# A change to a kernel

A Trainium2 kernel in raw Bass. Each change is traced through the code before it is run; then its result is given, and at the end why.

## The kernel

This version passes the check below. Parts that the changes do not touch are left out, as marked.

~~~python
from contextlib import ExitStack
import concourse.bass as bass
from concourse import mybir
ALU = mybir.AluOpType
ACT = mybir.ActivationFunctionType
AX_X = mybir.AxisListType.X
F32 = mybir.dt.float32
BF16 = mybir.dt.bfloat16
I32 = mybir.dt.int32
DVE_ENGINE = mybir.EngineType.DVE
PE_ENGINE = mybir.EngineType.PE
ACT_ENGINE = mybir.EngineType.Activation
SP_ENGINE = mybir.EngineType.SP
P = 128
TILES = 4
GE = TILES * P
SG = 4
SE = SG * GE
W = 64
EPS = 1e-5
NEWTON = 3
NEWTON_START = 0x5f375a86
RSTD_STEPS = 3 + 3 * NEWTON
ROOT_BY = 8.0 / 3.0
BT = 4
XCH = 2
RING = 4
PAIR = 2
PE2 = PAIR * GE
EF_LAG, MSG_LAG, H_LAG, SUM_LAG, ADD_LAG, SUPER_LAG = 1, 2, 3, 3, 4, 6
RAW, RAW_BEFORE = 8, 4
ORDER = [0, 2, 1, 3]
SRC_AT = 7
W1, IDS = W + 1, 13
PART = (6, PAIR * TILES - 6)
CLOSE_FROM = 20
SPARE = range(8, 10)
FETCH_ROWS, FETCH_STEPS = 16, 8
FETCHED = list(range(14, 103, FETCH_STEPS))
ACT_ROWS, ACT_STEPS, ACT_FROM = 12, 11, 6
ACT_FETCHED = [p + (p in FETCHED) for p in range(ACT_FROM + ACT_STEPS, 102, ACT_STEPS)]
def gnn_kernel(nc, x, src, dst, edge_attr, edge_weight, We1, be1, We2, be2, Wt, bt, Wn1, bn1, Wn2, bn2, out):
    N, C = x.shape
    E, F = edge_attr.shape
    SUPERS = 1 + E // SE
    G = SUPERS * SG
    SHARED = SUPERS * SE - E
    PAIRS = G // PAIR
    BODY = 4
    SLOTS = PAIR * BODY
    TURNS = SUPERS // 2
    FIRST_TURN = -(-(SPARE.stop + MSG_LAG) // BODY)
    SPAN_TABLES = 4
    SUFFIX_STEPS = next(n for n in range(16) if 1 << n >= SUPERS)
    STEPS = PAIRS + SUPER_LAG - 1
    ROWS = [P, G - P]
    BN = BT * P
    FULL = N // BN
    LAST = N - FULL * BN
    BLOCKS = [(P, BT)] * FULL + [(LAST, 1)]
    CHUNKS = FULL // XCH
    JOBS = BLOCKS + [(P, BT)] * RAW_BEFORE
    ZERO = -(-(N + W) // len(BLOCKS))
    assert C == P and F == 64 and E % SE and SUPERS % 2 == 0 and P < G <= 2 * P
    assert FULL % XCH == 0 and 0 < LAST <= P and 0 < SHARED <= GE
    assert TILES * C == BT * C and BT * C == BN and RAW == 2 * SG == SLOTS and RAW_BEFORE == SG
    table = nc.dram_tensor("node_table", (N, C), F32).ap()
    spans_dram = nc.dram_tensor("spans_dram", (G, 2), I32).ap()
    with ExitStack() as ctx:
        def sb(name, shape, dt=F32):
            return ctx.enter_context(nc.sbuf_tensor(name, shape, dt))
        def psum(name, shape):
            return ctx.enter_context(nc.psum_tensor(name, shape, F32))
        def sem(name):
            return ctx.enter_context(nc.semaphore(name))
# ... lines 76 to 84 left out
        bn2_all = sb("bn2_all", [P, C])
        x_sb = sb("x_sb", [P, len(BLOCKS), BT * C])
        staged_own = sb("staged_own", [P, 3, BT * C])
        raw_own = sb("raw_own", [P, RAW - RAW_BEFORE, GE])
# ... lines 89 to 189 left out
            def __init__(self, name, rows, n, at, free, bank, sums, counts, y, x_at):
                self.rows, self.bank, self.sums, self.counts, self.y, self.x_at = rows, bank, sums, counts, y, x_at
                self.at = at
                self.stats = sb(f"{name}_stats", [rows, n, 6])
                self.y_ps, self.y_ready, self.stats_ready, self.moments_ready = (
                    sem(f"{name}_{what}") for what in ("y_ps", "y_ready", "stats_ready", "moments_ready"))
                self.rstd_step, self.shift_ready, self.y_done = (
                    sem(f"{name}_{what}") for what in ("rstd_step", "shift_ready", "y_done"))
                self.free = free
        def tiled(a):
            return a.rearrange("p (t c) -> p t c", c=C)
# ... lines 201 to 206 left out
        def by_block(a):
            return a[0:FULL * BN].rearrange("(b p t) c -> p b (t c)", p=P, t=BT), a[FULL * BN:N]
# ... lines 209 to 211 left out
        def wait(eng, semaphore, value):
            if not (isinstance(value, int) and value <= 0):
                eng.wait_ge(semaphore, value)
        def wait_table(eng):
            for r, n in enumerate((RING, RING, len(BLOCKS) - 2 * RING)):
                eng.wait_ge(table_out[r], 16 * n)
        def live(i, k, lag):
            return not isinstance(i, int) or 0 <= i * BODY + k - lag < PAIRS
        def upto(n):
            return min(n, PAIRS) if isinstance(n, int) else n
        def super_at(i, k):
            return i * 2 + (k - SUPER_LAG) // 2
        def super_live(i, k):
            return k % 2 == 0 and (not isinstance(i, int) or 0 <= super_at(i, k) < SUPERS)
        def super_place(k):
            return (k - SUPER_LAG) * PAIR % SLOTS
        checked = {}
        def straight_line(eng, step, finish):
            for s in range(STEPS):
                if s == BODY:
                    eng.wait_ge(spans_ready, SPAN_TABLES)
                    eng.nop(nofuse=True)
                step(s // BODY, s % BODY)
                finish(s // BODY, s % BODY)
# ... lines 236 to 268 left out
        STAGE, TILE, Y, SCALE, ROWS_AT = 0, 1, 3, 0, 1
        def count_blocks(eng, name):
            blocks = eng.alloc_register(name)
            eng.reg_mov(blocks, 0)
            return blocks
        def lowest_of(engine, i):
            return nc.values_load(lowest[0:1, bass.ds(i * 2 - 2, 1)], engines=(engine,), min_val=0, max_val=N - 1)
        def finish_one(eng, blocks, low, work, last):
            b = eng.snap(blocks, min_val=0, max_val=FULL)
            with eng.If(low - b * BN >= BN):
                work(eng.snap(blocks, min_val=0, max_val=FULL - 1))
                if last:
                    eng.reg_add(blocks, blocks, 1)
        def widest_of(engine, m):
            return nc.values_load(widest[0:1, bass.ds(m, 1)], engines=(engine,), min_val=0, max_val=N - 1)
        def span_of(engine, g):
            return (nc.values_load(spans[0:1, bass.ds(g, 1), 0], engines=(engine,), min_val=0, max_val=N - 1),
                    nc.values_load(spans[0:1, bass.ds(g, 1), 1], engines=(engine,), min_val=0, max_val=N - 1))
        def least_of(engine, g):
            return nc.values_load_multi_w_load_instructions(
                spans[0:1, bass.ds(g, PAIR), 0], engines=(engine,), min_val=0, max_val=N - 1,
                skip_runtime_bounds_check_because="the least of the group's nodes, which the inputs bound")[1]
        def numbers_of(engine, p, parts):
            g = p * PAIR + PAIR - 1
            return nc.values_load_multi_w_load_instructions(
                src_rows[g % P:g % P + 1, g // P, :].rearrange("a (j p) -> a j p", j=TILES)
                [:, ORDER[TILES - 1], parts.start:parts.stop], engines=(engine,), min_val=0, max_val=N - 1,
                skip_runtime_bounds_check_because="the edge's source node, which the inputs bound")[1]
        def rows_of(p):
            if p in SPARE:
                return raw_own[:, (p - SPARE.start) * PAIR:(p - SPARE.start + 1) * PAIR, :]
            at = (p if p < SPARE.start else p - len(SPARE)) % BODY * PAIR
            return gathered[:, at:at + PAIR, :]
        def landing(p, part):
            if p in SPARE:
                return spare_in[p - SPARE.start][part], 16 * PART[part]
            n = p if p < SPARE.start else p - len(SPARE)
            return gather_in[n % BODY][part], n // BODY * (16 * PART[part])
        def added_for(p):
            if p >= CLOSE_FROM:
                return p - 1
            if p in SPARE:
                return RAW_BEFORE // PAIR + p - SPARE.start + 1
            return max(p - (BODY - 1) - (len(SPARE) if p < SPARE.stop + BODY else 0), 0)
        def by_group(a):
            return [a[E - SE:E].rearrange("(g e) -> g e", e=GE),
                    a[0:(P - SG) * GE].rearrange("(g e) -> g e", e=GE),
                    a[(P - SG) * GE:(G - SG) * GE].rearrange("(g e) -> g e", e=GE)]
        col, row = "(c a) -> c a", "(a c) -> a c"
        loads_first = [(wn1[:, :, :], Wn1.rearrange("(a k) c -> k a c", k=P)),
                       (bn1_all[:, :], bn1.rearrange(row, a=1).to_broadcast([P, C]))]
        loads_act = [(we1[0:F, :], We1), (we1[F:2 * F, :], We1), (be1_c[:, :], be1.rearrange(col, a=1)),
                     (we2[:, :], We2)]
        loads_sp = [(bt_c[:, :], bt.rearrange(col, a=1)), (wt_c[:, :], Wt.rearrange("a c -> c a")),
                    (be2_c[:, :], be2.rearrange(col, a=1))]
        loads_late = [(wn2[:, :], Wn2), (bn2_all[:, :], bn2.rearrange(row, a=1).to_broadcast([P, C]))]
        N_WEIGHTS = len(loads_act) + len(loads_sp)
        @block.sync
        def _(sp):
            def load_x(c):
                sp.dma_start(x_sb[:, c * XCH:(c + 1) * XCH, :],
                             x_blocks[:, c * XCH:(c + 1) * XCH, :]).then_inc(x_in[c], 16)
            def load_rows(tile, a, landed):
                last, first, second = by_group(a)
                for to, of in ((tile[0:SG, 0, :], last), (tile[SG:P, 0, :], first), (tile[0:ROWS[1], 1, :], second)):
                    sp.dma_start(to, of).then_inc(landed, 16)
            def edges_of(n):
                return (E - SE if n < 2 else (n // 2 - 1) * SE) + n % 2 * PE2
            def load_edges(n):
                of = edge_attr[bass.ds(edges_of(n), PE2), :]
                to = ea[n // 2 % 2][:, n % 2 * PAIR:(n % 2 + 1) * PAIR, :]
                if n < RAW // PAIR:
                    sp.dma_start(to, of.rearrange("(g p j) f -> p g (j f)", p=P, j=TILES)).then_inc(ea_in[n % BODY], 16)
                else:
                    sp.dma_start(to.rearrange("p g (j f) -> p (g j) f", j=TILES),
                                 of.rearrange("(t p) f -> p t f", p=P)).then_inc(ea_in[n % BODY], 16)
            def load_weights_of(n):
                sp.dma_start(ew[n // 2 % 2][:, n % 2 * PAIR:(n % 2 + 1) * PAIR, :].rearrange("p g e -> p (g e)"),
                             edge_weight[bass.ds(edges_of(n), PE2)].rearrange("(a e) -> a e", a=1).to_broadcast([P, PE2]))\
                    .then_inc(ew_in[n % BODY], 16)
            def load_raw_e(n, a, b):
                part = src[E - SE:E] if a < SG else src[0:SE]
                sp.dma_start(raw_e[:, a:b, :], part.rearrange("(g p j) -> p g j", p=P, j=TILES)
                             [:, a % SG:(b - 1) % SG + 1, :]).then_inc(raw_e_in[n], 16)
# ... lines 353 to 361 left out
            load_rows(dst_rows, dst, dst_in)
            for to, of in loads_sp:
                sp.dma_start(to, of).then_inc(weights_in, 16)
            for b, (rows, n) in enumerate(BLOCKS):
                sp.wait_ge(table_ready, b + 1)
                sp.dma_start(table_blocks[:, b, :] if b < FULL else table_last,
                             table_sb[b][0:rows, 0:n * C]).then_inc(table_out[min(b // RING, 2)], 16)
                if b == RING:
                    load_edges(0)
                    load_edges(1)
            load_weights_of(0)
            load_weights_of(1)
            sp.wait_ge(span_ready, 2)
            for r in range(2):
                sp.dma_start(spans_dram[r * P:r * P + ROWS[r], :], span_i[0:ROWS[r], r, :]).then_inc(span_out, 16)
            load_edges(2)
            load_edges(3)
            sp.wait_ge(span_out, 32)
            sp.dma_start(spans[:, :, :], spans_dram.rearrange("(a g) k -> a g k", a=1)).then_inc(spans_in, 16)
            for to, of in loads_late:
                sp.dma_start(to, of).then_inc(late_in, 16)
            load_weights_of(2)
            load_weights_of(3)
            def fetch_rows(n):
                f, at = divmod(n - (FETCHED[0] - FETCH_STEPS + 4), FETCH_STEPS)
                if not 0 <= f < len(FETCHED) or at * FETCH_ROWS >= P:
                    return
                if f == 0 and at == 0:
                    wait_table(sp)
                if at == 0 and f > 1:
                    sp.wait_ge(placed, f - 1)
                parts = range(at * FETCH_ROWS, min((at + 1) * FETCH_ROWS, P))
                rows = numbers_of(SP_ENGINE, FETCHED[f], parts)
                for part, row in zip(parts, rows):
                    sp.dma_start(fetched[part:part + 1, f % 2, :], table[bass.ds(row, 1), :])\
                        .then_inc(rows_in[f % 2], 16)
            for n in range(BODY, PAIRS):
                sp.wait_ge(eaT_ps, n - BODY + 1)
                load_edges(n)
                if n == BODY:
                    sp.wait_ge(src_in, 48)
                fetch_rows(n)
                sp.wait_ge(tw_ready, n - BODY + 1)
                load_weights_of(n)
            for n in range(PAIRS, FETCHED[-1] + 4):
                fetch_rows(n)
            sp.wait_ge(last.y_done, 1)
            sp.dma_start(out_last, x_sb[0:LAST, FULL, 0:C]).then_inc(y_out, 16)
        @block.gpsimd
        def _(pool):
            pool.memset(ident[:, :], 0.0).then_inc(ident_ready, 1)
            pool.wait_ge(ident_ready, 1)
            pool.affine_select(out=ident[:, :], in_=ident[:, :], compare_op=ALU.not_equal, fill=1.0,
                               base=0, pattern=[[-1, P]], channel_multiplier=1).then_inc(ident_ready, 1)
            pool.iota(window_ids[:, :], pattern=[[1, W]], base=0, channel_multiplier=0,
                      allow_small_or_imprecise_dtypes=True).then_inc(window_ids_ready, 1)
# ... lines 418 to 421 left out
            def gather_rows(to, rows, index, landed, by=16):
                pool.indirect_dma_start(to, None, rows, bass.IndirectOffsetOnAxis(index, 0)).then_inc(landed, by)
# ... lines 424 to 430 left out
            for p in range(RAW // PAIR, PAIRS):
# ... lines 432 to 434 left out
                for q in range(PAIR):
                    for t in range(TILES):
                        if p in FETCHED + ACT_FETCHED and q * TILES + t == PAIR * TILES - 1:
                            continue
                        if p < PAIRS - 1:
# ... lines 440 to 442 left out
                        gather_rows(rows_of(p)[:, q, t * C:(t + 1) * C], table,
                                    src_e[:, p * PAIR + q, t:t + 1], landed,
                                    32 if p in FETCHED + ACT_FETCHED and q * TILES + t == PAIR * TILES - 2 else 16)
        @block.scalar
        def _(act):
# ... lines 448 to 453 left out
            def zero_counts(b):
                at = slice(b * ZERO, min(N + W, (b + 1) * ZERO))
                nc.scalar.activation(counts[:, at], zero_c[:, :].to_broadcast([P, at.stop - at.start]), ACT.Copy)\
                    .then_inc(tables_zero, 1)
            for b, (rows, n) in enumerate(JOBS):
                act.wait_ge(xT_ps, b + 1)
                wait(act, table_ps, b - (RING - 1))
                nc.scalar.activation(xT[:, b % RING, 0:n, 0:rows],
                                     xT_banks[b % 2].rearrange("p (t n) -> p t n", t=BT)[:, 0:n, 0:rows],
                                     ACT.Copy).then_inc(xT_ready, 1)
                if b < len(BLOCKS):
                    zero_counts(b)
            act.wait_ge(weights_in, 16 * N_WEIGHTS)
            blocks = count_blocks(act, "act_blocks")
            act_staged = count_blocks(act, "act_staged")
            def copy_sums(g, k):
                act.wait_ge(sum_ps, g + 1)
                nc.scalar.activation(found[:, k % BODY, :, 0, :], pair_sums, ACT.Copy).then_inc(sums_ready, 1)
            def place_rows(p):
                act.wait_ge(pre_ready, p - (BODY - 1))
                to = rows_of(p)[:, PAIR - 1, (TILES - 1) * C:TILES * C]
                if p in FETCHED:
                    f = FETCHED.index(p)
                    act.wait_ge(rows_in[f % 2], (f // 2 + 1) * (16 * P))
                    nc.scalar.activation(to, fetched[:, f % 2, :], ACT.Copy).then_inc(placed, 1)
                else:
                    f = ACT_FETCHED.index(p)
                    act.wait_ge(act_rows_in[f % 2], (f // 2 + 1) * (16 * P))
                    nc.scalar.activation(to, act_fetched[:, f % 2, :], ACT.Copy).then_inc(act_placed, 1)
            def fetch_rows(s):
                f, at = divmod(s - ACT_FROM, ACT_STEPS)
                if not 0 <= f < len(ACT_FETCHED) or at * ACT_ROWS >= P:
                    return
                if f == 0 and at == 0:
                    act.wait_ge(src_in, 48)
                    wait_table(act)
                if at == 0 and f > 1:
                    act.wait_ge(act_placed, f - 1)
                parts = range(at * ACT_ROWS, min((at + 1) * ACT_ROWS, P))
                rows = numbers_of(ACT_ENGINE, ACT_FETCHED[f], parts)
                for part, row in zip(parts, rows):
                    act.dma_start(act_fetched[part:part + 1, f % 2, :], table[bass.ds(row, 1), :])\
                        .then_inc(act_rows_in[f % 2], 16)
            def relu(at):
                return nc.scalar.activation(at, at, ACT.Relu)
            def last_step(at):
                copy_sums(PAIRS - 2, PAIRS - 2)
                act.wait_ge(last_pre, 1)
                relu(h[:, at, :]).then_inc(last_h, 1)
                for t in range(TILES):
                    act.wait_ge(last_pre, 2 + t)
                    relu(h[:, at + 1, t * C:(t + 1) * C]).then_inc(last_h, 1)
            def copy_raw(n):
                act.wait_ge(raw_xT_ps, n + 1)
                nc.scalar.activation(raw_xT, raw_bank, ACT.Copy).then_inc(raw_xT_ready, 1)
            def step(i, k):
                s = i * BODY + k
                if s >= PAIRS + 2:
                    if s == PAIRS + 2:
                        last_step((PAIRS - 1) % BODY * PAIR)
                    return
                if live(i, k, ADD_LAG):
                    copy_sums(s - ADD_LAG, k - ADD_LAG)
                if TILE < k <= TILE + BT // 2 and 1 <= i < TURNS:
                    finish_one(act, blocks, low["now"], lambda b: copy_tiles((k - TILE - 1) * 2), False)
                if live(i, k, H_LAG):
                    g = s - H_LAG
                    at = g % BODY * PAIR
                    act.wait_ge(pre_ready, g + 1)
                    relu(h[:, at:at + PAIR, :].rearrange("p q e -> p (q e)")).then_inc(h_ready, 1)
                if s - 1 in FETCHED + ACT_FETCHED:
                    place_rows(s - 1)
                if live(i, k, 0):
                    act.wait_ge(eaT_ps, s + 1)
                    if s > BODY:
# ... lines 529 to 535 left out
                if s == 1:
                    act.wait_ge(table_out[1], 16 * RING)
                if live(i, k, 0):
                    if s < BODY:
                        for n in ([], [0], [1], [2, 3])[s]:
# ... lines 541 to 548 left out
            def weigh(s):
# ... lines 550 to 553 left out
                if s < RAW // PAIR:
                    to = to.rearrange("c (o q i p) -> c q o i p", o=2, q=PAIR, i=2)
                    of = of.rearrange("c q (p i o) -> c q o i p", i=2, o=2)
                    parts = [(to[:, q, :, :, :], of[:, q, :, :, :]) for q in range(PAIR)]
                else:
                    parts = [(to.rearrange("c (o m p) -> c o m p", o=2, p=P),
                              of.rearrange("c q (i o p) -> c o (q i) p", i=2, o=2))]
                for to, of in parts:
                    made = nc.scalar.activation(to, of, ACT.Sigmoid, bias=bt_c[:, :], scale=wt_c[:, :])
                made.then_inc(tw_ready, 1)
            def relu_h1(s):
                act.wait_ge(h1_ps, s + 1)
                nc.scalar.activation(h1[:, s % 2, :], psH[:, :, :].rearrange("p r e -> p (r e)"), ACT.Relu,
                                     bias=be1_c[:, :]).then_inc(h1_ready, 1)
            def copy_tiles(t):
                nc.scalar.activation(y_rows[:, t:t + 2, :].rearrange("p t c -> p (t c)"), y_ps, ACT.Copy)\
                    .then_inc(y_copied, 1)
            def make_rows(room, b, tiles):
                act.wait_ge(room.shift_ready, b + 1)
                act.nop(nofuse=True)
                for t in tiles:
                    nc.scalar.activation(room.x_at(b, t, 1).rearrange("p a c -> p (a c)"), room.y[:, t, :],
                                         ACT.Identity, bias=shift[:, t:t + 1], scale=rstd[:, t:t + 1])\
                        .then_inc(room.y_done, 1)
            def make_block(b):
                make_rows(full, b, range(BT))
                store_block(b)
            def store_block(b):
                act.wait_ge(full.y_done, b * BT + (BT + full.free))
                act.dma_start(out_blocks[:, bass.ds(b, 1), :], x_sb[:, bass.ds(b, 1), :]).then_inc(y_out, 16)
            def stage(b):
                for to, of in ((staged_counts, counts), (staged_sums, sums)):
                    nc.scalar.activation(to.rearrange("c (t p) -> c t p", t=BT),
                                         of[:, bass.ds(b * BN, BN)].rearrange("c (p t) -> c t p", t=BT), ACT.Copy)\
                        .then_inc(staged, 1)
            def stage_half(b):
                nc.scalar.activation(staged_sums.rearrange("c (t p) -> c t p", t=BT)[:, BT // 2:BT, :],
                                     sums[:, bass.ds(b * BN, BN)].rearrange("c (p t) -> c t p", t=BT)[:, BT // 2:BT, :],
                                     ACT.Copy).then_inc(end_staged, 1)
            def finish(i, k):
                if k == STAGE and 1 <= i <= TURNS:
                    low["before"] = low.get("now")
                if k == STAGE and 1 <= i < TURNS:
                    act.wait_ge(acc_added, (i * BODY - ADD_LAG + 1) * PAIR)
                    low["now"] = lowest_of(ACT_ENGINE, i)
                    finish_one(act, act_staged, low["now"], stage, True)
                if k == ROWS_AT and 2 <= i <= TURNS:
                    finish_one(act, blocks, low["before"], make_block, True)
# ... lines 602 to 620 left out
        def _(pe):
            def transpose_ids(a, b):
                rows = ids_f[0:ROWS[b], a, b, :].rearrange("g (j p) -> g j p", j=TILES)
                for q, j in enumerate(ORDER):
                    mm = nc.tensor.transpose(ids_banks[a][b][:, q * P:q * P + ROWS[b]], rows[:, j, :],
                                             ident[0:ROWS[b], 0:ROWS[b]])
                if a == 1 and b == 0:
                    rows = ids_f[0:RAW, a, b, :].rearrange("g (p j) -> g j p", j=TILES)
                    for q, j in enumerate(ORDER):
                        mm = nc.tensor.transpose(ids_banks[a][b][:, q * P:q * P + RAW], rows[:, j, :],
                                                 ident[0:RAW, 0:RAW])
                mm.then_inc((src_ps, dst_ps)[a], 1)
            def transpose_x(b):
                rows, n = JOBS[b]
                if b >= len(BLOCKS):
                    pe.wait_ge(raw_in[b - len(BLOCKS)], 16 * TILES)
                elif b % XCH == 0:
                    pe.wait_ge(x_in[b // XCH], 16)
                wait(pe, xT_ready, b - 1)
                of = x_sb[0:rows, b, :] if b < len(BLOCKS) else raw_rows[b - len(BLOCKS)]
                for q in range(n):
                    mm = nc.tensor.transpose(xT_banks[b % 2][:, q * P:q * P + rows],
                                             of[:, q * C:(q + 1) * C], ident[0:rows, 0:rows])
                mm.then_inc(xT_ps, 1)
            def multiply_x(b):
                rows, n = JOBS[b]
                pe.wait_ge(xT_ready, b + 1)
                wait(pe, table_ready, b - 3)
                for q in range(n):
                    mm = nc.tensor.matmul(table_banks[b % 4][0:rows, q * P:(q + 1) * P], xT[:, b % RING, q, 0:rows],
                                          wn1[:, 0, :], start=True, stop=True)
                mm.then_inc(table_ps, 1)
# ... lines 653 to 658 left out
            for b in range(2, 4):
                transpose_x(b)
            for b in range(2, len(JOBS)):
                if b + 2 < len(JOBS):
                    transpose_x(b + 2)
                multiply_x(b)
# ... lines 665 to 692 left out
            def multiply_tile(rows, room, at, bank):
                nc.tensor.matmul(bank, room.sums[:, at], wn2[:, :], start=True, stop=False)
                return nc.tensor.matmul(bank, room.counts[:, at], bn2_all[:, :], start=False, stop=True)
            def node_tiles(b, t):
                if t == 0:
                    pe.wait_ge(staged, b * 2 + 2)
                    pe.nop(nofuse=True)
                for q in range(2):
                    mm = multiply_tile(P, full, slice((t + q) * P, (t + q + 1) * P), y_ps[:, q * C:(q + 1) * C])
                if t + 2 == BT:
                    mm.then_inc(full.y_ps, 1)
            def add_up_both(to, k, q, t):
                hot = onehot[:, (k - SUM_LAG) % 2, :, 0:W].rearrange("p (a t) w -> p t a w", a=PAIR)[:, t, :, :]
                return nc.tensor.matmul(to, h[:, (k - SUM_LAG) % BODY * PAIR + q, t * C:(t + 1) * C], hot,
                                        start=(t == 0), stop=(t == TILES - 1))
            def step(i, k):
# ... lines 709 to 711 left out
                raw = isinstance(i, int) and i == 0
                if k == TILE and not (isinstance(i, int) and not 1 <= i < TURNS):
                    low["now"] = lowest_of(PE_ENGINE, i)
                if raw and k == 3:
# ... lines 716 to 727 left out
                if raw and k == 0:
                    pe.wait_ge(dst_moved, 2)
                    pe.wait_ge(table_ready, len(JOBS) - 1)
                    for r in range(2):
                        transpose_ids(1, r)
# ... lines 733 to 766 left out
                if live(i, k, EF_LAG):
                    if raw and k == EF_LAG:
                        pe.wait_ge(table_ready, len(JOBS))
                        pe.wait_ge(h1_ready, 1)
                    if not raw:
# ... lines 772 to 794 left out
            def sum_last(k):
                if not checked[PE_ENGINE]:
                    multiply_counts()
                pe.wait_ge(sums_ready, PAIRS - 1)
                for q in range(PAIR):
                    for t in range(TILES):
                        pe.wait_ge(last_h, 1 if q == 0 else 2 + t)
                        mm = add_up_both(last_banks[q], k, q, t)
                    mm.then_inc(sum_ps, 1)
            def multiply_counts():
                pe.wait_ge(last_counted, 2 * PAIR)
                nc.tensor.matmul(last.bank[0:LAST, 0:C], counts[:, FULL * BN:N], bn2_all[:, :], start=True, stop=False)
                b = pe.snap(blocks, min_val=0, max_val=FULL)
                with pe.If(b < FULL):
                    b = pe.snap(blocks, min_val=0, max_val=FULL - 1)
                    pe.wait_ge(staged, b * 2 + 1)
                    pe.nop(nofuse=True)
                    for t in range(BT):
                        nc.tensor.matmul(end_banks[t], staged_counts[:, t * P:(t + 1) * P], bn2_all[:, :],
                                         start=True, stop=False)
            def follow_gathers(s, part):
                p = s - MSG_LAG
                if isinstance(p, int) and RAW // PAIR <= p < PAIRS - 1:
                    landed, count = landing(p, part)
                    pe.wait_ge(landed, count)
            def raw_transposes(n):
                pe.wait_ge(raw_in[RAW_BEFORE + n], 16 * TILES)
                wait(pe, raw_ready, n)
                for q in range(TILES):
                    mm = nc.tensor.transpose(raw_bank[:, q * P:(q + 1) * P],
                                             raw_rows[RAW_BEFORE + n][:, q * C:(q + 1) * C], ident[:, :])
                mm.then_inc(raw_xT_ps, 1)
            def raw_product(n):
                pe.wait_ge(raw_xT_ready, n + 1)
                for q in range(TILES):
                    mm = nc.tensor.matmul(raw_bank[:, q * P:(q + 1) * P], raw_xT[:, q * P:(q + 1) * P],
                                          wn1[:, 0, :], start=True, stop=True)
                mm.then_inc(raw_ps, 1)
            def finish(i, k):
                pass
            def finish_all(b):
                pe.wait_ge(staged, b * 2 + 2)
                pe.nop(nofuse=True)
                for q in range(BT):
                    at = slice(q * P, (q + 1) * P)
                    mm = multiply_tile(P, full, at, full.bank[:, at])
                mm.then_inc(full.y_ps, 1)
# ... lines 842 to 864 left out
        def _(dve):
            def cast(a, rows, b, done):
                nc.vector.tensor_copy(ids_f[0:ROWS[b], a, b, :], rows[0:ROWS[b], b, :]).then_inc(done, 1)
            def spread(ids, a, b, ready):
                nc.vector.tensor_copy(ids[:, b * P:b * P + ROWS[b], :].rearrange("p g q -> p q g"),
                                      ids_banks[a][b].rearrange("p (q g) -> p q g", q=TILES)[:, :, 0:ROWS[b]])\
                    .then_inc(ready, 1)
            def find_spans(b):
                for n, op in enumerate((ALU.min, ALU.max)):
                    nc.vector.tensor_reduce(span_f[0:ROWS[b], b, n:n + 1], ids_f[0:ROWS[b], 1, b, :], AX_X, op)\
                        .then_inc(span_found, 1)
            def move_ids(b):
                nc.vector.tensor_scalar(ids_f[0:ROWS[b], 1, b, :], ids_f[0:ROWS[b], 1, b, :],
                                        span_f[0:ROWS[b], b, 0:1], None, ALU.subtract).then_inc(dst_shifted, 1)
            def add_bias(to, bank):
                rows, n = to.shape[0], to.shape[1] // C
                return nc.vector.tensor_tensor(
                    tiled(to), tiled(bank[0:rows, 0:n * C]),
                    bn1_all[0:rows, :].rearrange("p (a c) -> p a c", a=1).to_broadcast([rows, n, C]), ALU.add)
            def add_bias_of(b):
                rows, n = JOBS[b]
                dve.wait_ge(table_ps, b + 1)
                add_bias(table_sb[b][0:rows, 0:n * C] if b < len(BLOCKS) else raw_rows[b - len(BLOCKS)],
                         table_banks[b % 4]).then_inc(table_ready, 1)
            def find_lowest():
# ... lines 890 to 897 left out
                nc.vector.tensor_reduce(least_from[:, 0, 0:SUPERS], spans[:, :, 0].rearrange("a (m g) -> a m g", g=SG),
                                        AX_X, ALU.min).then_inc(lowest_step, 1)
                dve.wait_ge(spans_ready, 2)
                nc.vector.tensor_reduce(widest_all[:, :], widest[:, :], AX_X, ALU.max).then_inc(spans_ready, 1)
                for n in range(SUFFIX_STEPS):
                    dve.wait_ge(lowest_step, n + 2)
                    nc.vector.tensor_tensor(least_from[:, (n + 1) % 2, 0:SUPERS], least_from[:, n % 2, 0:SUPERS],
                                            least_from[:, n % 2, 1 << n:(1 << n) + SUPERS], ALU.min)\
                        .then_inc(lowest_step, 1)
                dve.wait_ge(lowest_step, SUFFIX_STEPS + 2)
# ... lines 908 to 932 left out
            dve.wait_ge(wn1_in, 32)
            for b in range(len(JOBS)):
                add_bias_of(b)
                ids_part(b)
            dve.wait_ge(window_ids_ready, 2)
            dve.wait_ge(weights_in, 16 * N_WEIGHTS)
            dve.wait_ge(tables_zero, 1 + len(BLOCKS))
            windows = dve.alloc_register("dve_windows")
            dve.reg_mov(windows, 0)
            wide_groups = dve.alloc_register("dve_wide_groups")
            dve.reg_mov(wide_groups, 0)
            def dst_of(g):
                return dst_e[:, bass.ds(g, 1), :].rearrange("p a t -> p (a t)")
            def find_hits(to, dst_at):
                tiles = to.shape[1]
                return nc.vector.tensor_tensor(
                    to, window_ids[:, :].rearrange("p (a w) -> p a w", a=1).to_broadcast([P, tiles, W]),
                    dst_at.rearrange("p (t a) -> p t a", a=1).to_broadcast([P, tiles, W]), ALU.is_equal)
            def add_tiles(to, hot):
                return nc.vector.tensor_reduce(to, hot.rearrange("p t w -> p w t"), AX_X, ALU.add)
            def add_at(to, lo, what):
                at = to[:, bass.ds(lo, W)]
                return nc.vector.tensor_tensor(at, at, what, ALU.add)
            def add_found(lo, place, q):
                at = acc[:, :, bass.ds(lo, W)]
                return nc.vector.tensor_tensor(at, at, found[:, place, q, :, :], ALU.add)
# ... lines 959 to 987 left out
            def make_pre(to, of, rows):
                return nc.vector.tensor_tensor(to, of, rows, ALU.add)
            def hot(g, k, q):
                dst = dst_of(g * PAIR + q)
                for t in range(TILES):
                    made = nc.vector.tensor_scalar(
                        onehot[:, (k - MSG_LAG) % 2, q * TILES + t, :].rearrange("p (a b) -> p a b", b=IDS),
                        split_ids[:, :, 0:IDS], dst[:, t:t + 1], None, ALU.is_equal)
                made.then_inc(onehot_ready, 1)
            def hits(g, k):
                dve.wait_ge(onehot_ready, (g + 1) * PAIR)
                nc.vector.tensor_reduce(
                    found[:, (k - MSG_LAG) % BODY, :, 1, :],
                    onehot[:, (k - MSG_LAG) % 2, :, 0:W].rearrange("p (q t) w -> p q w t", q=PAIR), AX_X, ALU.add)\
                    .then_inc(hits_ready, 1)
            def second_layer(g, k):
                dve.wait_ge(ef_ps, g + 1)
                nc.vector.scalar_tensor_tensor(efw[:, (k - EF_LAG) % 2, :],
                                               psE[:, :, :].rearrange("p r e -> p (r e)"), be2_c[:, :],
                                               tw[:, (k - EF_LAG) % 2, :], ALU.add, ALU.mult)\
                    .then_inc(efw_ready, 1)
            def first_layer(g, k):
                dve.wait_ge(h1_ps, g + 1)
                nc.vector.tensor_scalar(h1[:, k % 2, :], psH[:, :, :].rearrange("p r e -> p (r e)"), be1_c[:, :], 0.0,
                                        ALU.add, ALU.max).then_inc(h1_ready, 1)
            def pre(g, i, k):
                place = (k - MSG_LAG) % BODY
                at = slice(place * PAIR, (place + 1) * PAIR)
                dve.wait_ge(msg_ps, g + 1)
                if isinstance(g, int) and g < RAW // PAIR:
                    rows = raw_pairs[g]
                    if g < RAW_BEFORE // PAIR:
                        dve.wait_ge(table_ready, len(BLOCKS) + (g + 1) * PAIR)
                    else:
                        dve.wait_ge(raw_ready, (g + 1) * PAIR - RAW_BEFORE)
                else:
                    slot = (place - len(SPARE)) % BODY * PAIR
                    rows = rows_of(g) if isinstance(g, int) else gathered[:, slot:slot + PAIR, :]
                    for part in range(2):
                        landed, count = (landing(g, part) if isinstance(g, int)
                                         else (gather_in[slot // PAIR][part], (i - 1) * (16 * PART[part])))
                        dve.wait_ge(landed, count)
                make_pre(h[:, at, :], psM[:, :, :], rows).then_inc(pre_ready, 1)
            def step(i, k):
# ... lines 1032 to 1038 left out
                if isinstance(i, int) and s > PAIRS:
                    last_step(s)
                    return
                if live(i, k, ADD_LAG):
                    g = s - ADD_LAG
                    lows = ahead.pop(k) if k in ahead else least_of(DVE_ENGINE, g * PAIR)
                    dve.wait_ge(sums_ready, g + 1)
                    wait(dve, acc_added, g * PAIR)
                    add_found(lows[0], (k - ADD_LAG) % BODY, 0).then_inc(acc_added, 1)
                if live(i, k, MSG_LAG):
                    g = s - MSG_LAG
                    if isinstance(g, int) and g == 0:
                        dve.wait_ge(dst_e_ready, 2)
                    hot(g, k, 0)
                if live(i, k, ADD_LAG):
                    g = s - ADD_LAG
                    dve.wait_ge(acc_added, g * PAIR + 1)
                    add_found(lows[1], (k - ADD_LAG) % BODY, 1).then_inc(acc_added, 1)
                if live(i, k, MSG_LAG):
                    hot(s - MSG_LAG, k, 1)
                    hits(s - MSG_LAG, k)
                if isinstance(i, int) and s == PAIRS:
                    dve.wait_ge(sum_ps, PAIRS - 2)
                    for q in range(PAIR):
                        hot(PAIRS - 1, k + 1, q)
                    hits(PAIRS - 1, k + 1)
                    for n in range(PAIRS - 3, PAIRS):
                        last_lows[n] = least_of(DVE_ENGINE, n * PAIR)
                    second_layer(PAIRS - 1, k)
                    pre(PAIRS - 2, i, k)
                    return
                if isinstance(i, int) and s == 0:
                    for r in range(2):
                        dve.wait_ge(dst_ps, 1 + r)
                        spread(dst_e, 1, r, dst_e_ready)
                    add_raw_bias(0)
                if live(i, k, 0) and not (isinstance(i, int) and s < BODY):
                    first_layer(s, k)
                if live(i, k, MSG_LAG):
                    pre(s - MSG_LAG, i, k)
                if isinstance(i, int) and s == 2:
                    add_raw_bias(2)
                if live(i, k, EF_LAG):
                    if isinstance(i, int) and s < ADD_LAG:
                        dve.wait_ge(tw_ready, s - EF_LAG + 1)
                    second_layer(s - EF_LAG, k)
                if isinstance(i, int) and s == 1:
                    add_raw_bias(1)
                    find_lowest()
                if k < BODY - 1 and live(i, k + 1, ADD_LAG):
                    ahead[k + 1] = least_of(DVE_ENGINE, (s + 1 - ADD_LAG) * PAIR)
            last_lows = {}
            def last_step(s):
                at = (PAIRS - 1) % BODY * PAIR
                if s == PAIRS + 1:
                    g = s - ADD_LAG
                    dve.wait_ge(sums_ready, g + 1)
                    for q in range(PAIR):
                        dve.wait_ge(acc_added, g * PAIR + q)
                        add_found(last_lows[g][q], g % BODY, q).then_inc(acc_added, 1)
                    dve.wait_ge(hits_ready, PAIRS)
                    for n in range(2 * PAIR):
                        if n == 0:
                            dve.wait_ge(acc_added, (g + 1) * PAIR)
# ... lines 1103 to 1105 left out
                        add_at(counts, last_lows[g][q], found[:, g % BODY, q, 1, :]).then_inc(last_counted, 1)
                    if not checked[DVE_ENGINE]:
                        stage_first_counts()
                    dve.wait_ge(msg_ps, PAIRS)
# ... lines 1110 to 1123 left out
            def add_sums(g, q, of):
                dve.wait_ge(acc_added, g * PAIR + q)
                add_at(sums, last_lows[g][q], of).then_inc(acc_added, 1)
            def pre_tile(at, t):
                of = slice(t * C, (t + 1) * C)
                dve.wait_ge(last_gather_in[1 + t], 16)
                make_pre(h[:, at, of], psM[:, 1, of], rows_of(PAIRS - 1)[:, 1, of]).then_inc(last_pre, 1)
            def add_raw_bias(n):
                dve.wait_ge(raw_ps, n + 1)
                add_bias(raw_rows[RAW_BEFORE + n], raw_bank).then_inc(raw_ready, 1)
            blocks = count_blocks(dve, "dve_blocks")
            def stage_one(b, to, of):
                nc.vector.tensor_copy(to.rearrange("c (t p) -> c t p", t=BT),
                                      of[:, bass.ds(b * BN, BN)].rearrange("c (p t) -> c t p", t=BT))\
                    .then_inc(staged, 1)
            def stage(b):
                stage_one(b, staged_counts, counts)
                stage_one(b, staged_sums, sums)
            def stage_first_counts():
                b = dve.snap(blocks, min_val=0, max_val=FULL)
                with dve.If(b < FULL):
                    dve.wait_ge(last_counted, 2 * PAIR)
                    dve.nop(nofuse=True)
                    stage_one(dve.snap(blocks, min_val=0, max_val=FULL - 1), staged_counts, counts)
            def make_y(room, b, n, product):
                nc.vector.scalar_tensor_tensor(room.y, room.x_at(b, 0, n), 2.0, product,
                                               ALU.mult, ALU.add).then_inc(room.y_ready, 1)
                dve.wait_ge(room.y_ready, b + 1)
                dve.nop(nofuse=True)
                for t in range(n):
                    nc.vector.bn_stats(room.stats[:, t, :], room.y[:, t, :]).then_inc(room.stats_ready, 1)
            def moments(room, b, n):
                dve.wait_ge(room.stats_ready, b * n + n)
                dve.nop(nofuse=True)
                for t in range(n):
                    nc.vector.bn_aggr(mean_var[0:room.rows, room.at, :][:, t, :], room.stats[:, t, :])\
                        .then_inc(room.moments_ready, 1)
                dve.wait_ge(room.moments_ready, b * n + n)
            def start_scale(room, b, at):
                nc.vector.tensor_scalar(var[0:room.rows, at], mean_var[0:room.rows, at, 1], EPS, None, ALU.add)\
                    .then_inc(room.rstd_step, 1)
                dve.wait_ge(room.rstd_step, b * RSTD_STEPS + 1)
                nc.vector.tensor_scalar(bits[0:room.rows, at], var[0:room.rows, at].bitcast(I32), 1, None,
                                        ALU.logical_shift_right).then_inc(room.rstd_step, 1)
                dve.wait_ge(room.rstd_step, b * RSTD_STEPS + 2)
                nc.vector.tensor_scalar(rstd[0:room.rows, at].bitcast(I32), bits[0:room.rows, at], -1.0,
                                        float(NEWTON_START), ALU.mult, ALU.add).then_inc(room.rstd_step, 1)
            def newton(room, b, at, n):
                before = b * RSTD_STEPS + (3 + 3 * n)
                to, own, x = half[0:room.rows, at], rstd[0:room.rows, at], var[0:room.rows, at]
                dve.wait_ge(room.rstd_step, before)
                nc.vector.tensor_tensor(to, own, x, ALU.mult).then_inc(room.rstd_step, 1)
                dve.wait_ge(room.rstd_step, before + 1)
                nc.vector.scalar_tensor_tensor(to, to, -0.5, own, ALU.mult, ALU.mult).then_inc(room.rstd_step, 1)
                dve.wait_ge(room.rstd_step, before + 2)
                nc.vector.scalar_tensor_tensor(own, to, 1.5, own, ALU.add, ALU.mult).then_inc(room.rstd_step, 1)
            def find_shift(room, b, at):
                dve.wait_ge(room.rstd_step, b * RSTD_STEPS + RSTD_STEPS)
                nc.vector.scalar_tensor_tensor(shift[0:room.rows, at], mean_var[0:room.rows, at, 0], -1.0,
                                               rstd[0:room.rows, at], ALU.mult, ALU.mult).then_inc(room.shift_ready, 1)
            def scale(room, b, at):
                start_scale(room, b, at)
                for m in range(NEWTON):
                    newton(room, b, at, m)
                find_shift(room, b, at)
# ... lines 1189 to 1204 left out
            def make_row(room, b, t):
                nc.vector.tensor_scalar(room.x_at(b, t, 1), room.y[:, t:t + 1, :],
                                        rstd[0:room.rows, room.at][:, t:t + 1], shift[0:room.rows, room.at][:, t:t + 1],
                                        ALU.mult, ALU.add).then_inc(room.y_done, 1)
            def block_y(b):
                dve.wait_ge(y_copied, b * 2 + 2)
                dve.nop(nofuse=True)
                make_y(full, b, BT, y_rows)
            def block_scale(b):
                moments(full, b, BT)
                scale(full, b, full.at)
            low = {}
            def finish(i, k):
                if k == SCALE and not (isinstance(i, int) and not 2 <= i <= TURNS):
                    finish_one(dve, blocks, lowest_of(DVE_ENGINE, i - 1), block_scale, True)
                if k == STAGE and not (isinstance(i, int) and not 1 <= i < TURNS):
                    low["now"] = lowest_of(DVE_ENGINE, i)
                if k == Y and not (isinstance(i, int) and not 1 <= i < TURNS):
                    finish_one(dve, blocks, low["now"], block_y, False)
            def y_of(b):
                dve.wait_ge(full.y_ps, b + 1)
                dve.nop(nofuse=True)
                make_y(full, b, BT, tiled(full.bank[:, :]))
            def end_tile(b, t):
                return nc.vector.scalar_tensor_tensor(full.y[:, t:t + 1, :], full.x_at(b, t, 1), 2.0,
                                                      tiled(end_banks[t]), ALU.mult, ALU.add)
            def last_y():
                dve.wait_ge(last.y_ps, 1)
                make_y(last, 0, 1, tiled(last.bank[0:LAST, 0:C]))
                moments(last, 0, 1)
            def finish_all(b):
                stage(b)
                y_of(b)
                moments(full, b, BT)
                scale(full, b, full.at)
# ... lines 1240 to 1282 left out
_INS = ['x', 'src', 'dst', 'edge_attr_64', 'edge_weight', 'L0_gnn_We1', 'L0_gnn_be1', 'L0_gnn_We2', 'L0_gnn_be2',
        'L0_gnn_Wt', 'L0_gnn_bt', 'L0_gnn_Wn1', 'L0_gnn_bn1', 'L0_gnn_Wn2', 'L0_gnn_bn2']
_OUT = ((6250, 128), 'float32')
def kernel(**inputs):
# ... lines 1287 to 1292 left out
    for name in _INS:
        a = _np.ascontiguousarray(inputs[name])
        arrays[f"in_{name}"] = a
        args.append(nc.dram_tensor(f"in_{name}", a.shape, _mybir.dt.from_np(a.dtype), kind="ExternalInput").ap())
    shape, dtype = _OUT
    args.append(nc.dram_tensor("out_y", shape, _mybir.dt.from_np(_np.dtype(dtype)), kind="ExternalOutput").ap())
# ... lines 1299 to 1302 left out
~~~

## The check

Each version is built for the chip and then run in the instruction-level simulator with its race detector on. The run must end, and the outputs must be finite and agree with the reference within bounds. A version can fail by a data race, a semaphore race, a deadlock, NaN or inf, wrong values, a read of memory that it has not written, or a refusal by the build. The simulator fills memory that was never written with NaN and refuses most reads of bytes that still belong to an earlier tile.

## Change 1, to the kernel above

~~~diff
--- before.py
+++ after.py
@@ -33,12 +33,22 @@
 SRC_AT = 7
 W1, IDS = W + 1, 13
 PART = (6, PAIR * TILES - 6)
-CLOSE_FROM = 20
 SPARE = range(8, 10)
-FETCH_ROWS, FETCH_STEPS = 16, 8
-FETCHED = list(range(14, 103, FETCH_STEPS))
-ACT_ROWS, ACT_STEPS, ACT_FROM = 12, 11, 6
-ACT_FETCHED = [p + (p in FETCHED) for p in range(ACT_FROM + ACT_STEPS, 102, ACT_STEPS)]
+def row_steps(first, tiles):
+    steps, ends = {}, []
+    for f, rows in enumerate(tiles):
+        for n, count in enumerate(rows):
+            at = sum(rows[:n])
+            steps[first + n] = (f, range(at, at + count))
+        first += len(rows)
+        ends.append(first)
+        assert sum(rows) == P
+    return steps, ends
+EVEN, DENSE = 8 * [16], 3 * [20, 16] + [20]
+FETCH_STEPS, FETCHED = row_steps(10, [EVEN] + 4 * [DENSE, DENSE, EVEN])
+FETCHED = [n + 4 - 8 for n in FETCHED]
+ACT_STEPS, ACT_FETCHED = row_steps(6, [16 * [8]] + 8 * [2 * [16, 12, 12, 12, 12]])
+ACT_FETCHED = [p + (p in FETCHED) for p in ACT_FETCHED]
 def gnn_kernel(nc, x, src, dst, edge_attr, edge_weight, We1, be1, We2, be2, Wt, bt, Wn1, bn1, Wn2, bn2, out):
     N, C = x.shape
     E, F = edge_attr.shape
@@ -305,8 +315,6 @@
             n = p if p < SPARE.start else p - len(SPARE)
             return gather_in[n % BODY][part], n // BODY * (16 * PART[part])
         def added_for(p):
-            if p >= CLOSE_FROM:
-                return p - 1
             if p in SPARE:
                 return RAW_BEFORE // PAIR + p - SPARE.start + 1
             return max(p - (BODY - 1) - (len(SPARE) if p < SPARE.stop + BODY else 0), 0)
@@ -383,14 +391,13 @@
             load_weights_of(2)
             load_weights_of(3)
             def fetch_rows(n):
-                f, at = divmod(n - (FETCHED[0] - FETCH_STEPS + 4), FETCH_STEPS)
-                if not 0 <= f < len(FETCHED) or at * FETCH_ROWS >= P:
+                if n not in FETCH_STEPS:
                     return
-                if f == 0 and at == 0:
+                f, parts = FETCH_STEPS[n]
+                if f == 0 and parts.start == 0:
                     wait_table(sp)
-                if at == 0 and f > 1:
+                if parts.start == 0 and f > 1:
                     sp.wait_ge(placed, f - 1)
-                parts = range(at * FETCH_ROWS, min((at + 1) * FETCH_ROWS, P))
                 rows = numbers_of(SP_ENGINE, FETCHED[f], parts)
                 for part, row in zip(parts, rows):
                     sp.dma_start(fetched[part:part + 1, f % 2, :], table[bass.ds(row, 1), :])\
@@ -481,15 +488,14 @@
                     act.wait_ge(act_rows_in[f % 2], (f // 2 + 1) * (16 * P))
                     nc.scalar.activation(to, act_fetched[:, f % 2, :], ACT.Copy).then_inc(act_placed, 1)
             def fetch_rows(s):
-                f, at = divmod(s - ACT_FROM, ACT_STEPS)
-                if not 0 <= f < len(ACT_FETCHED) or at * ACT_ROWS >= P:
+                if s not in ACT_STEPS:
                     return
-                if f == 0 and at == 0:
+                f, parts = ACT_STEPS[s]
+                if f == 0 and parts.start == 0:
                     act.wait_ge(src_in, 48)
                     wait_table(act)
-                if at == 0 and f > 1:
+                if parts.start == 0 and f > 1:
                     act.wait_ge(act_placed, f - 1)
-                parts = range(at * ACT_ROWS, min((at + 1) * ACT_ROWS, P))
                 rows = numbers_of(ACT_ENGINE, ACT_FETCHED[f], parts)
                 for part, row in zip(parts, rows):
                     act.dma_start(act_fetched[part:part + 1, f % 2, :], table[bass.ds(row, 1), :])\
@@ -1072,10 +1078,10 @@
                         dve.wait_ge(dst_ps, 1 + r)
                         spread(dst_e, 1, r, dst_e_ready)
                     add_raw_bias(0)
+                if live(i, k, MSG_LAG):
+                    pre(s - MSG_LAG, i, k)
                 if live(i, k, 0) and not (isinstance(i, int) and s < BODY):
                     first_layer(s, k)
-                if live(i, k, MSG_LAG):
-                    pre(s - MSG_LAG, i, k)
                 if isinstance(i, int) and s == 2:
                     add_raw_bias(2)
                 if live(i, k, EF_LAG):
~~~

### Trace

**Step 1. The hunks in order.**
- Constants: `CLOSE_FROM` goes. `row_steps` builds `FETCH_STEPS`/`FETCHED` and `ACT_STEPS`/`ACT_FETCHED` as step tables with uneven row counts.
- `added_for`: the `p - 1` branch is removed. This touches Pool's room wait for `gathered`.
- SP `fetch_rows`: looks up `FETCH_STEPS`. It touches `fetched`, `rows_in`, `placed`.
- ACT `fetch_rows`: looks up `ACT_STEPS`. It touches `act_fetched`, `act_rows_in`, `act_placed`.
- DVE `step`: `pre` moves ahead of `first_layer`. It touches `psM`, `psH`, `h`, `h1`, `pre_ready`, `h1_ready`.

**Step 2. The new lists.** `EVEN` has 8 entries summing to 128. `DENSE` is 20, 16, 20, 16, 20, 16, 20: 7 entries, sum 128. From 10 the ends are 18, 25, 32, 40, 47, 54, 62, 69, 76, 84, 91, 98, 106. Subtracting 4 gives `FETCHED` = 14, 21, 28, 36, 43, 50, 58, 65, 72, 80, 87, 94, 102.

For ACT, `16 * [8]` takes steps 6 to 21 and ends at 22. Each of the eight others takes 10 steps and sums to 128, so the ends are 22, 32, 42, 52, 62, 72, 82, 92, 102. With `p + (p in FETCHED)`, 72 becomes 73 and 102 becomes 103. The lists are disjoint and neither holds a spare pair 8 or 9. The assertion in `row_steps` holds.

**Step 3. What is PAIRS?** E is not printed. `PAIRS = G // PAIR` = 2 * SUPERS with SUPERS even, so it is a multiple of 4. The old list includes pair 102. `numbers_of` for it reads g = 205, row 77 of the second column of `src_rows`. With PAIRS = 100, `ROWS[1]` would be 72 and that row would lie outside what `load_rows` writes, so the passing version needs at least 104. The tail loop `range(PAIRS, FETCHED[-1] + 4)` has upper end 106; it has work only if PAIRS is below 106. Together these point to PAIRS = 104, G = 208, `ROWS[1]` = 80. The value 104 is inferred from these uses, not printed. The last pair would then be 103, which is now in `ACT_FETCHED`; the old largest entry was 102.

**Step 4. Slot room without CLOSE_FROM.** Does `p - 3` suffice? Pair 20 uses place (20 - 2) % 4 = 2, last held by pair 16. `added_for(20)` is 17, and seventeen completed pairs include pair 16. Pair 10 takes place 0 after pair 4 and gets 10 - 3 - 2 = 5, which covers 0 to 4. Pair 103 takes place 1 after pair 99 and gets 100. The semaphore waited on is in lines 432 to 434, left out; with a count of finished pairs, `return max(p - (BODY - 1) - ...` covers the previous holder.

**Step 5. SP schedule and buffers.** Tile f = 0 uses n = 10 to 17 and belongs to pair 14; f = 1 uses 18 to 24; f = 2 starts at 25 in buffer 0 after `placed` reaches 1, so pair 14's copy is done. The last, f = 12, starts at 98 with `placed` at least 11, which covers f = 10, the earlier holder of buffer 0. `rows_in` counts 16 * 128 per tile, matching `(f // 2 + 1) * (16 * P)`.

Could ACT at s = p + 1 block SP? SP must reach n = p + 3, which needs `eaT_ps` up to p + 1 and, for the preceding n, `tw_ready` p - 1. ACT has passed those steps before reaching p + 1. For f = 12, steps 98 to 105 are covered by the main loop to 103 and the tail to 105. No cycle is visible here.

**Step 6. ACT schedule and buffers.** Pair 22 is fetched in steps 6 to 21 and placed at s = 23. Tile f = 2 begins at step 32 after `act_placed` reaches 1. Tile f = 8 runs in steps 92 to 101, needs `act_placed` 7, and pair 82 was placed at 83. Its numbers come from g = 207, row 79, inside the 80 rows. `place_rows(103)` runs at s = 104, before the return at `s >= PAIRS + 2`, and waits for `act_rows_in[0]` at 5 * 2048, which tiles 0, 2, 4, 6, 8 supply. ACT's side of pair 103 can finish.

**Step 7. Value loads.** `numbers_of` now loads up to 20 values on SP (16 before) and 16 on ACT (12 before). The Trainium skill does not say how many registers this costs, so no refusal can be derived; it stays a minor risk.

**Step 8. DVE order.** Does `pre(s - 2)` now need something from `first_layer(s)`? `pre` waits `msg_ps` of pair s - 2, whose `efw` came from `second_layer` in DVE step s - 1. `first_layer(s)` makes h1 for `EF_LAG` = 1, used in PE step s + 1. The data flow has no path from `first_layer(s)` to message s - 2. The PE order inside `step` is left out, so a queue cycle there is not excluded, only not shown.

**Step 9. Pool at pair 103.** The printed line is

`if p in FETCHED + ACT_FETCHED and q * TILES + t == PAIR * TILES - 1: continue`

It stands before `if p < PAIRS - 1:`. For p = 103 the gather of q = 1, t = 3 is therefore never issued, whichever semaphore the hidden lines 440 to 442 select. The q = 1, t = 2 gather increments by 32 rather than 16. For ordinary pairs that doubling balances the skipped tile, because both share `gather_in[...][1]`.

**Step 10. Who waits for pair 103?** `follow_gathers` excludes it by `p < PAIRS - 1`. Its second group is consumed in `pre_tile`:

`dve.wait_ge(last_gather_in[1 + t], 16)`

Each t has its own semaphore. Tile 3 waits on `last_gather_in[4]`. The extra 16 from tile 2 would go to tile 2's semaphore, `last_gather_in[3]`, if Pool's hidden indexing matches this wait, as the one wait per tile implies. `place_rows(103)` increments `act_placed`, not `last_gather_in`, so nothing printed raises index 4.

Must `pre_tile` run for t = 3? Its calls are in left-out lines, but ACT's `last_step` waits `last_pre` up to `2 + t` = 5 and PE's `sum_last` waits `last_h` up to 5: one for q = 0, four for the tiles. All four tiles have to be made. DVE stops at the wait for tile 3, ACT at `last_pre` 5, PE at `last_h` 5, and the final sums never finish.

**Step 11. Could other faults come earlier?** Pair 103's ACT copy and DVE's read of that tile have no `act_placed` wait between them, but DVE is held before that read, so no race arises there. Pairs 14 to 102 balance as in steps 4 to 6.

**Step 12. Forecast.** The strongest finding is the last pair entering `ACT_FETCHED` through `102 + 1`: its last gather is skipped while a dedicated semaphore is still awaited. It follows on every schedule, given PAIRS = 104. Register use and the hidden PE order are only possibilities. The run is expected to hang near its end.

Verdict before the run: it deadlocks (chance of passing: 7 in 100).

### Result

The version failed with a semaphore race.

~~~text
SemaphoreRace: DVE (I-41767) waits for semaphore $157 last_gather_in3 >= 16, which can be met part-way through Pool (I-14912) (incremented it to 32): on hardware the wait may pass before all of it has landed.
~~~

## Trying a fix

Steps 9 and 10 found this fault: `last_gather_in3` is tile 2's semaphore in `pre_tile`, waiting for 16, and Pool's 32 is the doubled increment for pair 103. Only the last pair has dedicated semaphores, so a repair must move that entry of `ACT_FETCHED`, from `102 + 1` to 101.

~~~diff
--- before.py
+++ after.py
@@ -49,5 +49,5 @@
 FETCHED = [n + 4 - 8 for n in FETCHED]
 ACT_STEPS, ACT_FETCHED = row_steps(6, [16 * [8]] + 8 * [2 * [16, 12, 12, 12, 12]])
-ACT_FETCHED = [p + (p in FETCHED) for p in ACT_FETCHED]
+ACT_FETCHED = [p - (p in FETCHED) for p in ACT_FETCHED]
 def gnn_kernel(nc, x, src, dst, edge_attr, edge_weight, We1, be1, We2, be2, Wt, bt, Wn1, bn1, Wn2, bn2, out):
     N, C = x.shape
~~~

Pairs 73 and 103 become 71 and 101, neither in `FETCHED`. Pair 103 gets all its gathers, each counting 16. The rows of pair 71 are issued in ACT steps 62 to 71 and copied at 72; those of 101 in 92 to 101, copied at 102. Buffer reuse and `act_placed` counts hold. DVE's read follows the copy through `sums_ready`. Left-out lines around the moved `pre` and the wider room count remain the main risk, so a pass is likely, not certain. Chance of passing: 80 in 100.

The patched version passed the check.

The patched version passed but was not run on a chip. The patch cures the fault: pair 103 is an ordinary last pair again, and the step tables stay. Pairs 71 and 101 are copied one step after their last fetch. "Steps 9 and 10 found this fault" goes too far: they traced the increment of 32 to tile 2's semaphore, but took it for a hang and not for a race. "Only the last pair has dedicated semaphores" is false: `spare_in[p - SPARE.start][part]` serves pairs 8 and 9. "Must" is too strong: `7 * [...]` would drop 103 too.

## Why change 1 failed

The check's rule, read from its message: a wait must not be satisfiable part-way through one DMA's increment. On a chip this could do harm: the DMA page of the Trainium skill has 16 engines post +1 each and Pool add the excess, so the count can be reached before all data lands, and DVE may add stale rows. The old lists ended at 102 and 95, which kept the last pair out. Lines 440 to 442, which choose the semaphore of the last pair's gathers, are left out; the message shows that the increment to 32 falls on `last_gather_in3`.

The trace in hindsight. Steps 9 and 10 found the skipped gather and the misplaced increment, but step 10 counted the extra 16 only as missing from tile 3. It did not ask what a wait for half of one DMA's increment means. In tile order t = 2 comes before t = 3, so that wait is a semaphore race whether or not the later hang occurs. The hang remains likely on the printed lines, though no run showed it; the patched version removes the cause of both. Step 11, which asks for earlier faults, passes over this wait, and step 12 and the verdict forecast a hang where the check reported the race. Step 5 also has a harmless slip: at n = p + 3 the wait `n - BODY + 1` asks `eaT_ps` for p, not p + 1.

To carry over. When a list of special cases is regenerated, test its end entries against the branches for the last item. Check every wait on a DMA's semaphore for a value that lies inside one DMA's increment, above all where an increment is doubled to balance a skipped one.
